# A change to a kernel

A Trainium2 kernel in Tile for eight cores. Each change is traced through the code before it is run; then its result is given, and at the end why.

## The inputs

From the reference program:

~~~python
kernel_name = 'mk_seq_preln_d1_jaxref_r4_86093f'
~~~

The reference program's inputs, by name, type and shape, before any split over the cores:

~~~text
L0_attn_hidden_states: bfloat16 [2, 2048, 256]
L0_attn_Wq: bfloat16 [256, 256]
L0_attn_bq: bfloat16 [256]
L0_attn_Wk: bfloat16 [256, 256]
L0_attn_bk: bfloat16 [256]
L0_attn_Wv: bfloat16 [256, 256]
L0_attn_bv: bfloat16 [256]
L0_attn_Ws: bfloat16 [256, 256]
L0_attn_bs: bfloat16 [256]
L0_ffn_Wg: bfloat16 [256, 8]
L0_ffn_bg: bfloat16 [8]
L0_ffn_W1: bfloat16 [8, 256, 1024]
L0_ffn_b1: bfloat16 [8, 1024]
L0_ffn_W2: bfloat16 [8, 1024, 256]
L0_ffn_b2: bfloat16 [8, 256]
~~~

## The kernel

This version passes the check below.

~~~python
import numpy as np
import concourse.bass as bass
from concourse import mybir
from concourse.masks import make_identity
from concourse.kernels.custom_comms.mesh import tile_mesh_allgather_device
BF = mybir.dt.bfloat16
F32 = mybir.dt.float32
I32 = mybir.dt.int32
AF = mybir.ActivationFunctionType
ALU = mybir.AluOpType
AX = mybir.AxisListType
ET = mybir.EngineType
EPS = 1e-5
NE = 8
def input_shard_spec():
    return {"L0_attn_hidden_states": (None, ("core_a", "core_b", "hbm"), None)}
def kernel(tc, ins, outs):
    nc = tc.nc
    x = ins["L0_attn_hidden_states"]
    out = outs[0]
    V, S, T, G, SY = nc.vector, nc.scalar, nc.tensor, nc.gpsimd, nc.sync
    from contextlib import ExitStack
    es = ExitStack()
    const = es.enter_context(tc.sbuf_pool(name="const", bufs=1))
    work = es.enter_context(tc.sbuf_pool(name="work", bufs=2))
    ppool = es.enter_context(tc.sbuf_pool(name="probs", bufs=4))
    psC = es.enter_context(tc.psum_pool(name="psC", bufs=1))
    psM = es.enter_context(tc.psum_pool(name="psM", bufs=2))
    psS = es.enter_context(tc.psum_pool(name="psS", bufs=2))
    def misc(shape, dt=F32):
        return psM.tile(shape, dt, tag="m", name="m")
    def score_tile(shape=(128, 2, 512), dt=F32):
        return psS.tile(list(shape), dt, tag="sc", name="sc")
    es.enter_context(tc.manual_schedule(engines={ET.PE, ET.Activation, ET.SP}))
    def after(inst, other, cls=mybir.DependencyClass.NoSync):
        tc.add_manual_dep(
            inst.ins, other.ins.name,
            mybir.DependencyInfo(cls, mybir.DependencyReason.DATA),
            reason="keeps the first exchange ahead")
    wraw = {}
    xt = [const.tile([128, 2, 256], BF, name=f"xt{b}") for b in range(2)]
    def load_x(b):
        SY.dma_start(out=xt[b][:], in_=x[b].rearrange("(p j) d -> p j d", j=2))
    def load_w(n, eng):
        t = const.tile([128, 2, 256], BF, name="raw" + n)
        eng.dma_start(out=t[:], in_=ins["L0_attn_" + n].rearrange("(a p) e -> p a e", p=128))
        wraw[n] = t
    load_x(0)
    load_w("Wk", S)
    ident = const.tile([128, 128], BF, name="ident")
    identf = const.tile([128, 128], F32, name="identf")
    make_identity(nc, ident[:])
    KA = [[const.tile([128, 8, 256], BF, name=f"KA{b}{r}") for r in range(2)] for b in range(2)]
    VA = [[const.tile([128, 8, 2, 8, 18], BF, name=f"VA{b}{r}") for r in range(2)] for b in range(2)]
    flat = lambda t: t[:].rearrange("p r f -> p r f") if len(t.shape) == 3 else t[:].rearrange("p r j h d -> p r (j h d)")
    cm = tc.collective(replica_groups=[list(range(8))], shared_outs=[flat(t) for b in range(2) for t in KA[b] + VA[b]], sems=8)
    cc = cm.__enter__()
    vraw = const.tile([8, 128], BF, name="vraw")
    V.memset(vraw[:], 0.0)
    for i, n in enumerate(("L0_attn_bk", "L0_attn_bq", "L0_attn_bs")):
        G.dma_start(out=vraw[2 * i : 2 * i + 2, :], in_=ins[n].rearrange("(a p) -> a p", p=128))
    load_w("Wv", SY)
    load_w("Wq", S)
    load_w("Ws", SY)
    load_x(1)
    hm = np.zeros((128, 12), np.float32)
    for p in range(128):
        hm[p, (p // 16) % 4] = 1.0
    hm[:, 4:12] = np.arange(8)
    hmask = const.tile([128, 12], F32, name="hmask")
    SY.dma_start(out=hmask[:], in_=nc.inline_tensor(hm, name="hm")[:])
    vl = [const.tile([128, 2, 2, 8, 18], BF, name=f"vl{b}") for b in range(2)]
    kl = [const.tile([128, 2, 256], BF, name=f"kl{b}") for b in range(2)]
    for b in range(2):
        V.memset(vl[b][:, :, :, :, 16:18], 1.0)
    w1 = [const.tile([128, 2, 1024], BF, name=f"w1_{e}") for e in range(NE)]
    w2 = [const.tile([128, 8, 256], BF, name=f"w2_{e}") for e in range(NE)]
    vecs = const.tile([128, 128], BF, name="vecs")
    bv_bc = const.tile([128, 256], BF, name="bv_bc")
    bg_bc = const.tile([128, NE], BF, name="bg_bc")
    wg_bf = const.tile([128, 2, NE], BF, name="wg_bf")
    b2 = const.tile([NE, 256], BF, name="b2")
    xr = const.tile([128, 4, 256], F32, name="xr")
    wg = const.tile([128, 2, NE], F32, name="wg")
    def late_loads():
        SY.dma_start(out=vecs[0:64, :], in_=ins["L0_ffn_b1"].rearrange("e (c p) -> (e c) p", p=128))
        SY.dma_start(out=bv_bc[:], in_=ins["L0_attn_bv"][:].partition_broadcast(128))
        SY.dma_start(out=bg_bc[:], in_=ins["L0_ffn_bg"][:].partition_broadcast(128))
        SY.dma_start(out=wg_bf[:], in_=ins["L0_ffn_Wg"].rearrange("(a p) e -> p a e", p=128))
        SY.dma_start(out=b2[:], in_=ins["L0_ffn_b2"][:, :])
        for c in range(4):
            G.tensor_tensor(xr[:, c, :], xt[c // 2][:, c % 2, :], bv_bc[:], ALU.add)
        G.tensor_copy(wg[:], wg_bf[:])
    def weight_loads(behind):
        for e in range(NE):
            i = SY.dma_start(out=w1[e][:], in_=ins["L0_ffn_W1"][e].rearrange("(a p) f -> p a f", p=128))
            if e == 0:
                after(i, behind, mybir.DependencyClass.Sync)
        for e in range(NE):
            SY.dma_start(out=w2[e][:], in_=ins["L0_ffn_W2"][e].rearrange("(c p) d -> p c d", p=128))
    warm = const.tile([128, 1], F32, name="warm")
    epst = const.tile([128, 1], F32, name="epst")
    V.memset(warm[:], 1.0)
    V.memset(epst[:], EPS)
    S.activation(warm[:], warm[:], AF.Sqrt)
    def rstd_of(mv, n, tag):
        ve = work.tile([128, n], F32, tag=tag + "ve", name="ve")
        V.tensor_scalar(ve[:], mv[:, :, 1], EPS, None, ALU.add)
        sh = work.tile([128, n], I32, tag=tag + "sh", name="sh")
        V.tensor_scalar(sh[:], ve[:].bitcast(I32), 1, None, ALU.logical_shift_right)
        yi = work.tile([128, n], I32, tag=tag + "yi", name="yi")
        V.tensor_scalar(yi[:], sh[:], -1.0, float(0x5F3759DF), ALU.mult, ALU.add)
        y = yi[:].bitcast(F32)
        for it in range(2):
            t = work.tile([128, n], F32, tag=tag + "t", name="t")
            V.tensor_tensor(t[:], ve[:], y, ALU.mult)
            V.scalar_tensor_tensor(t[:], t[:], -0.5, y, ALU.mult, ALU.mult)
            y2 = work.tile([128, n], F32, tag=tag + f"y{it}", name="y2")
            V.scalar_tensor_tensor(y2[:], t[:], 1.5, y, ALU.add, ALU.mult)
            y = y2[:]
        return y
    xnT = [const.tile([128, 2, 256], BF, name=f"xnT{b}") for b in range(2)]
    def ln(b):
        st = work.tile([128, 2, 6], F32, tag="st", name="st")
        mv = work.tile([128, 2, 2], F32, tag="mv", name="mv")
        for j in range(2):
            V.bn_stats(st[:, j, :], xt[b][:, j, :])
        for j in range(2):
            V.bn_aggr(mv[:, j, :], st[:, j, :])
        sd = work.tile([128, 2], F32, tag="sd", name="sd")
        S.activation(sd[:], mv[:, :, 1], AF.Sqrt, bias=epst[:])
        rs = work.tile([128, 2], F32, tag="rs", name="rs")
        V.reciprocal(rs[:], sd[:])
        xn = work.tile([128, 2, 256], BF, tag="xn", name="xn")
        for j in range(2):
            V.tensor_scalar(xn[:, j, :], xt[b][:, j, :], mv[:, j, 0:1], rs[:, j : j + 1], ALU.subtract, ALU.mult)
        return xn
    def prep_tr(b, xn):
        ps = misc([128, 2, 256], BF)
        for j in range(2):
            for eb in range(2):
                T.transpose(ps[:, eb, j * 128 : (j + 1) * 128], xn[:, j, eb * 128 : (eb + 1) * 128], ident[:])
        V.tensor_copy(xnT[b][:], ps[:])
    def prep_k(b):
        ps = misc([128, 2, 256])
        for rt in range(2):
            for eb in range(2):
                T.matmul(ps[:, rt, :], wT["Wk"][:, eb, rt * 128 : (rt + 1) * 128], xnT[b][:, eb, :], start=eb == 0, stop=eb == 1)
        S.activation(kl[b][:, 0, :], ps[:, 0, :], AF.Identity, bias=bk[:, 0:1])
        V.tensor_scalar(kl[b][:, 1, :], ps[:, 1, :], bk[:, 1:2], None, ALU.add)
    def prep_v(b):
        ps = misc([128, 2, 256])
        for j in range(2):
            for eb in range(2):
                T.matmul(ps[:, j, :], xnT[b][:, eb, j * 128 : (j + 1) * 128], wT["Wv"][:, eb, :], start=eb == 0, stop=eb == 1)
        for rt in range(2):
            V.tensor_copy(vl[b][:, rt, :, :, 0:16], ps[:, :, rt * 128 : (rt + 1) * 128].rearrange("p j (h d) -> p j h d", d=16))
    def exchange(i, dst, src):
        inc = cc.remote_dma_broadcast_einops(flat(dst), src, remote_sem=cc.sems[i], repeat="R p f -> S p R f")
        cc.wait_inc(cc.sems[i], inc, acquire=[flat(dst)])
    def send_k(b, r):
        exchange(4 * b + r, KA[b][r], kl[b][:, r, :])
    def send_v(b, r):
        exchange(4 * b + 2 + r, VA[b][r], vl[b][:, r].rearrange("p j h d -> p (j h d)"))
    qx, qps, qth = {}, {}, {}
    def prep_q_mm(c):
        ps = misc([128, 4, 128])
        for k, n in enumerate(("Wq", "Ws")):
            for rt in range(2):
                for eb in range(2):
                    T.matmul(ps[:, 2 * k + rt, :], wT[n][:, eb, rt * 128 : (rt + 1) * 128], xnT[c // 2][:, eb, (c % 2) * 128 : (c % 2 + 1) * 128], start=eb == 0, stop=eb == 1)
        qps[c] = ps
    def prep_q_act(c):
        ps = qps[c]
        th = work.tile([128, 2, 128], F32, tag="th", name="th", bufs=1)
        for rt in range(2):
            S.activation(th[:, rt, :], ps[:, 2 + rt, :], AF.Tanh, bias=hbs[:, rt : rt + 1], scale=0.5)
        q1 = work.tile([128, 2, 128], BF, tag="q1", name="q1")
        qm = work.tile([128, 2, 4, 128], BF, tag="qm", name="qm", bufs=1)
        t = work.tile([128, 2, 4, 128], BF, tag="qx", name="qx", bufs=4)
        s1 = work.tile([128, 2, 128], BF, tag="s1", name="s1")
        for rt in range(2):
            V.tensor_scalar(q1[:, rt, :], ps[:, rt, :], bq[:, rt : rt + 1], None, ALU.add)
        for j in range(4):
            V.tensor_scalar(qm[:, :, j, :], q1[:], hmask[:, j : j + 1], None, ALU.mult)
        for rt in range(2):
            V.tensor_scalar(s1[:, rt, :], th[:, rt, :], 0.05, 1.0, ALU.mult, ALU.add)
            last = V.tensor_tensor(t[:, rt], qm[:, rt], s1[:, rt : rt + 1, :].to_broadcast([128, 4, 128]), ALU.mult)
        qx[c] = t
        return last
    slots = [(c, g, j, rt) for c in range(4) for rt in range(2) for g in range(8) for j in range(2)]
    sc_tiles, p_tiles, accs = {}, {}, {}
    def emit_scores(k):
        c, g, j, rt = slots[k]
        ps = score_tile()
        for rg in range(2):
            sl = slice(64 * rg, 64 * rg + 64)
            T.matmul(ps[:, rg, :], KA[c // 2][rt][sl, g, j * 128 : (j + 1) * 128], qx[c][sl, rt, :, :], start=True, stop=True)
        sc_tiles[k] = ps
    def emit_exp(k):
        p = ppool.tile([128, 2, 512], BF, tag="p", name="p")
        S.activation(p[:], sc_tiles.pop(k)[:], AF.Exp, scale=0.25)
        p_tiles[k] = p
    def emit_ctx(k):
        c, g, j, rt = slots[k]
        if k % 32 == 0:
            accs[c] = [psC.tile([128, 16, 17], F32, tag=f"acc{h}", name=f"acc{h}") for h in range(2)]
        p = p_tiles.pop(k)
        for rg in range(2):
            for jj in range(4):
                h = rt * 8 + rg * 4 + jj
                for hf in range(2):
                    sl = slice(64 * hf, 64 * hf + 64)
                    last = T.matmul(
                        accs[c][hf][:, h, :],
                        p[sl, rg, jj * 128 : (jj + 1) * 128],
                        VA[c // 2][rt][sl, g, j, h - 8 * rt, 0:17],
                        start=(k % 32 == 0 and rg == 0 and jj == 0),
                        stop=(k % 32 == 31 and rg == 1 and jj == 3),
                        skip_group_check=True,
                    )
        return last
    x2, x2n, xm, xf, wt, acc, hpre, lg = {}, {}, {}, {}, {}, {}, {}, {}
    def post_norm(c):
        a0, a1 = accs.pop(c)
        cs = work.tile([128, 16, 17], F32, tag="cs", name="cs", bufs=1)
        V.tensor_copy(cs[:], a0[:])
        V.tensor_tensor(cs[:], cs[:], a1[:], ALU.add)
        rc = work.tile([128, 16], F32, tag="rc", name="rc")
        V.reciprocal(rc[:], cs[:, :, 16])
        t = work.tile([128, 16, 16], F32, tag="x2", name="x2")
        V.tensor_tensor(t[:], cs[:, :, 0:16], rc[:].unsqueeze(2).to_broadcast([128, 16, 16]), ALU.mult)
        tf = t[:].rearrange("p h d -> p (h d)")
        V.tensor_tensor(tf, tf, xr[:, c, :], ALU.add)
        x2[c] = tf
        st = work.tile([128, 6], F32, tag="st2", name="st2")
        V.bn_stats(st[:], tf)
        mv = work.tile([128, 1, 2], F32, tag="mv2", name="mv2")
        V.bn_aggr(mv[:, 0, :], st[:])
        rs = rstd_of(mv[:], 1, "m")
        n = work.tile([128, 256], F32, tag="x2n", name="x2n", bufs=1)
        V.tensor_scalar(n[:], tf, mv[:, 0, 0:1], rs[:, 0:1], ALU.subtract, ALU.mult)
        x2n[c] = n
    def post_tr(c):
        ps = misc([128, 2, 128])
        for eb in range(2):
            T.transpose(ps[:, eb, :], x2n[c][:, eb * 128 : (eb + 1) * 128], identf[:])
        f = work.tile([128, 2, 128], F32, tag="xf", name="xf")
        V.tensor_copy(f[:], ps[:])
        b = work.tile([128, 2, 128], BF, tag="xm", name="xm")
        V.tensor_copy(b[:], f[:])
        xf[c], xm[c] = f, b
    def gate_mm(c):
        ps = misc([128, NE])
        for eb in range(2):
            T.matmul(ps[:], xf[c][:, eb, :], wg[:, eb, :], start=eb == 0, stop=eb == 1)
        l = work.tile([128, NE], F32, tag="l", name="l")
        V.tensor_tensor(l[:], ps[:], bg_bc[:], ALU.add)
        m8 = work.tile([128, 8], F32, tag="m8", name="m8")
        V.max(m8[:], l[:])
        nmd = work.tile([128, 1], F32, tag="nmd", name="nmd")
        V.tensor_scalar(nmd[:], m8[:, 0:1], m8[:, 1:2], -0.5, ALU.add, ALU.mult)
        ix = work.tile([128, 8], mybir.dt.uint32, tag="ix", name="ix")
        V.max_index(ix[:], m8[:], l[:])
        fx = work.tile([128, 2], F32, tag="fx", name="fx")
        V.tensor_copy(fx[:], ix[:, 0:2])
        mk = work.tile([128, NE], F32, tag="mk", name="mk")
        V.tensor_scalar(mk[:], hmask[:, 4:12], fx[:, 0:1], 0.5, ALU.is_equal, ALU.mult)
        mk2 = work.tile([128, NE], F32, tag="mk2", name="mk2")
        V.tensor_scalar(mk2[:], hmask[:, 4:12], fx[:, 1:2], 0.5, ALU.is_equal, ALU.mult)
        V.tensor_tensor(mk[:], mk[:], mk2[:], ALU.add)
        lg[c] = (l, nmd, mk)
    def gate_act(c):
        l, nmd, mk = lg[c]
        ex = work.tile([128, NE], F32, tag="ex", name="ex")
        S.activation(ex[:], l[:], AF.Tanh, bias=nmd[:])
        w = const.tile([128, NE], F32, name=f"w{c}")
        V.scalar_tensor_tensor(w[:], ex[:], 1.0, mk[:], ALU.add, ALU.mult)
        wt[c] = w
    def post_b2(c):
        ps = misc([NE, 128])
        T.transpose(ps[:], wt[c][:], identf[:])
        wb = work.tile([NE, 128], BF, tag="wb", name="wb")
        V.tensor_copy(wb[:], ps[:])
        lg[c] = wb
    def post_b2b(c):
        ps2 = misc([128, 256])
        T.matmul(ps2[:], lg[c][:], b2[:], start=True, stop=True)
        a = const.tile([128, 256], F32, name=f"accum{c}")
        V.tensor_tensor(a[:], ps2[:], x2[c], ALU.add)
        acc[c] = a
    def w1_half(c, e, hf, full=False):
        if e == 0 and (hf == 0):
            hpre[c] = work.tile([128, NE, 8, 128], BF, tag="hpre", name="hpre", bufs=2)
        n = 8 if full else 4
        ps = score_tile((128, 8, 128)) if full else misc([128, 4, 128])
        f0 = 0 if full else hf * 4
        for f in range(n):
            for eb in range(2):
                T.matmul(ps[:, f, :], w1[e][:, eb, (f0 + f) * 128 : (f0 + f + 1) * 128], xm[c][:, eb, :], start=eb == 0, stop=eb == 1)
        V.tensor_tensor(
            hpre[c][:, e, f0 : f0 + n, :], ps[:],
            b1T[:, e * 8 + f0 : e * 8 + f0 + n].unsqueeze(2).to_broadcast([128, n, 128]), ALU.add)
    def gelu(c, e, n=2):
        v = hpre[c][:, e : e + n, :, :]
        S.activation(v, v, AF.Gelu)
    obs = {}
    def w2_exp(c, e):
        ps = misc([128, 256])
        for f in range(8):
            T.matmul(ps[:], hpre[c][:, e, f, :], w2[e][:, f, :], start=f == 0, stop=f == 7)
        dst = acc[c]
        if e == NE - 1:
            dst = obs[c] = work.tile([128, 256], BF, tag="ob", name="ob")
        V.scalar_tensor_tensor(dst[:], ps[:], wt[c][:, e : e + 1], acc[c][:], ALU.mult, ALU.add)
    every = const.tile([128, 4, 8, 256], BF, name="every")
    outv = out.rearrange("b (r p j) d -> b j p r d", r=8, j=2)
    def send(c):
        tile_mesh_allgather_device(tc, every[:, c, :, :], obs[c][:], "R p f -> S p R f", replica_groups=[list(range(8))])
        SY.dma_start(out=outv[c // 2, c % 2], in_=every[:, c, :, :])
    wT = {}
    def weight_T(n, eng):
        ps = score_tile((128, 2, 256), BF)
        for rb in range(2):
            for eb in range(2):
                T.transpose(ps[:, eb, rb * 128 : (rb + 1) * 128], wraw[n][:, rb, eb * 128 : (eb + 1) * 128], ident[:])
        t = const.tile([128, 2, 256], BF, name=n + "T")
        (S.copy if eng is S else V.tensor_copy)(t[:], ps[:])
        wT[n] = t
    xn0 = ln(0)
    weight_T("Wk", S)
    ps = misc([128, 8], BF)
    T.transpose(ps[:], vraw[:], ident[0:8, 0:8])
    vT = const.tile([128, 8], F32, name="vT")
    S.copy(vT[:], ps[:])
    bk, bq = vT[:, 0:2], vT[:, 2:4]
    prep_tr(0, xn0)
    prep_k(0)
    send_k(0, 0)
    weight_T("Wv", S)
    prep_v(0)
    send_v(0, 0)
    send_k(0, 1)
    send_v(0, 1)
    hbs = const.tile([128, 2], F32, name="hbs")
    V.tensor_scalar(hbs[:], vT[:, 4:6], 0.5, None, ALU.mult)
    xn1 = ln(1)
    weight_T("Wq", S)
    weight_T("Ws", V)
    prep_q_mm(0)
    S.activation(warm[:], warm[:], AF.Exp)
    prep_q_act(0)
    prep_tr(1, xn1)
    prep_k(1)
    for r in range(2):
        send_k(1, r)
    prep_v(1)
    for r in range(2):
        send_v(1, r)
    cm.__exit__(None, None, None)
    late_loads()
    make_identity(nc, identf[:])
    emit_scores(0)
    emit_scores(1)
    b1T = const.tile([128, 64], F32, name="b1T")
    def load_b1():
        ps = misc([128, 64], BF)
        T.transpose(ps[:], vecs[0:64, :], ident[0:64, 0:64])
        V.tensor_copy(b1T[:], ps[:])
    bg = {}
    def at(k, f, *a):
        bg.setdefault(k, []).append((f, a))
    for c in range(1, 4):
        at(c * 4, prep_q_mm, c)
        at(c * 4 + 2, prep_q_act, c)
    at(26, load_b1)
    for c in range(3):
        k0 = (c + 1) * 32
        at(k0 + 1, post_norm, c)
        at(k0 + 8, post_tr, c)
        at(k0 + 9, gate_mm, c)
        at(k0 + 12, gate_act, c)
        at(k0 + 14, post_b2, c)
        at(k0 + 16, post_b2b, c)
        for i in range(16):
            at(k0 + 10 + 2 * i if c < 2 else k0 + 13 + i, w1_half, c, i // 2, i % 2)
    kb = 32 * 3 + 10
    late = []
    for c in range(2):
        for e in range(0, NE, 2):
            at(kb, gelu, c, e)
            for ee in (e, e + 1):
                if c == 1 and ee >= 4:
                    late.append((c, ee))
                else:
                    at(kb, w2_exp, c, ee)
    at(kb, send, 0)
    for i, (c, ee) in enumerate(late):
        at(kb + 1 + i, w2_exp, c, ee)
    at(kb + 1 + len(late), send, 1)
    LAG = 1
    for k in range(128):
        if 2 <= k + 1 < 128:
            emit_scores(k + 1)
        emit_exp(k)
        if k >= LAG:
            last = emit_ctx(k - LAG)
            if k == LAG + 1:
                weight_loads(last)
        for f, a in bg.get(k, []):
            f(*a)
    for k in range(128 - LAG, 128):
        emit_ctx(k)
    post_norm(3)
    for e in range(0, NE, 2):
        gelu(2, e)
        w2_exp(2, e)
        w2_exp(2, e + 1)
        if e == 2:
            post_tr(3)
    for e in range(NE + 2):
        if e < NE:
            w1_half(3, e, 0, full=True)
        if e == 0:
            gate_mm(3)
        if 1 <= e <= NE:
            gelu(3, e - 1, 1)
        if e == 1:
            gate_act(3)
            post_b2(3)
            send(2)
        if e == 2:
            post_b2b(3)
        if e >= 2:
            w2_exp(3, e - 2)
    send(3)
    es.close()
~~~

## The check

Each version is built for the chip and then run in the instruction-level simulator with its race detector on. The run must end, and the outputs must be finite and agree with the reference within bounds. A version can fail by a data race, a semaphore race, a deadlock, NaN or inf, wrong values, a read of memory that it has not written, or a refusal by the build. The simulator fills memory that was never written with NaN and refuses most reads of bytes that still belong to an earlier tile. Tile gives a tile its slot at its first write; tiles of one tag take their slots in the order in which the code first writes them, while other ready work may be reordered; a deadlock over slots is found when the kernel is built. The race detector takes semaphore waits and drains, with what follows from them, as order. Queue order serves between TensorE's matmuls and transposes, except in the row-tile case below; on another engine it does not order a compute instruction's write after an earlier compute instruction's read, whatever the distance. It also counts as data races, when nothing orders them, two engines on one PSUM bank and 32-partition quadrant, reads included; two matmuls from different row tiles of one tiling mode into one bank and quadrant; and two Pool instructions in which different Q7 cores both read or both write the same 16 partitions, the cores being counted from each operand's start partition. A wait on an engine's compute instruction covers its earlier compute instructions. Most reads of SBUF or PSUM bytes last written under another tensor's name are refused, padding included.

## Change 1, to the kernel above

~~~diff
--- before.py
+++ after.py
@@ -11,6 +11,7 @@
 AX = mybir.AxisListType
 ET = mybir.EngineType
 EPS = 1e-5
+LIMIT = 60.0
 NE = 8
 def input_shard_spec():
     return {"L0_attn_hidden_states": (None, ("core_a", "core_b", "hbm"), None)}
@@ -52,8 +53,9 @@
     make_identity(nc, ident[:])
     KA = [[const.tile([128, 8, 256], BF, name=f"KA{b}{r}") for r in range(2)] for b in range(2)]
     VA = [[const.tile([128, 8, 2, 8, 18], BF, name=f"VA{b}{r}") for r in range(2)] for b in range(2)]
+    NK = const.tile([128, 8, 2], F32, name="NK")
     flat = lambda t: t[:].rearrange("p r f -> p r f") if len(t.shape) == 3 else t[:].rearrange("p r j h d -> p r (j h d)")
-    cm = tc.collective(replica_groups=[list(range(8))], shared_outs=[flat(t) for b in range(2) for t in KA[b] + VA[b]], sems=8)
+    cm = tc.collective(replica_groups=[list(range(8))], shared_outs=[flat(t) for b in range(2) for t in KA[b] + VA[b]] + [NK[:]], sems=9)
     cc = cm.__enter__()
     vraw = const.tile([8, 128], BF, name="vraw")
     V.memset(vraw[:], 0.0)
@@ -63,16 +65,20 @@
     load_w("Wq", S)
     load_w("Ws", SY)
     load_x(1)
-    hm = np.zeros((128, 12), np.float32)
+    hm = np.zeros((128, 20), np.float32)
     for p in range(128):
         hm[p, (p // 16) % 4] = 1.0
     hm[:, 4:12] = np.arange(8)
-    hmask = const.tile([128, 12], F32, name="hmask")
+    for p in range(128):
+        hm[p, 12 + p // 16] = 1.0
+    hmask = const.tile([128, 20], F32, name="hmask")
     SY.dma_start(out=hmask[:], in_=nc.inline_tensor(hm, name="hm")[:])
     vl = [const.tile([128, 2, 2, 8, 18], BF, name=f"vl{b}") for b in range(2)]
     kl = [const.tile([128, 2, 256], BF, name=f"kl{b}") for b in range(2)]
     for b in range(2):
         V.memset(vl[b][:, :, :, :, 16:18], 1.0)
+    hb = const.tile([128, 8], BF, name="hb")
+    V.tensor_copy(hb[:], hmask[:, 12:20])
     w1 = [const.tile([128, 2, 1024], BF, name=f"w1_{e}") for e in range(NE)]
     w2 = [const.tile([128, 8, 256], BF, name=f"w2_{e}") for e in range(NE)]
     vecs = const.tile([128, 128], BF, name="vecs")
@@ -187,7 +193,76 @@
             V.tensor_scalar(s1[:, rt, :], th[:, rt, :], 0.05, 1.0, ALU.mult, ALU.add)
             last = V.tensor_tensor(t[:, rt], qm[:, rt], s1[:, rt : rt + 1, :].to_broadcast([128, 4, 128]), ALU.mult)
         qx[c] = t
-        return last
+        qs = work.tile([128, 2, 128], BF, tag="qs", name="qs", bufs=1)
+        V.tensor_tensor(qs[:], q1[:], s1[:], ALU.mult)
+        V.tensor_tensor(qsq[:, :, c * 128 : (c + 1) * 128], qs[:], qs[:], ALU.mult)
+    ksq = [const.tile([128, 2, 256], BF, name=f"ksq{b}") for b in range(2)]
+    qsq = const.tile([128, 2, 512], BF, name="qsq")
+    slow = const.tile([128, 4, 256], BF, name="slow")
+    use = const.tile([128, 256], mybir.dt.uint16, name="use")
+    V.memset(use[:], 0)
+    nk = const.tile([128, 2], F32, name="nk")
+    def guard_norms():
+        for b in range(2):
+            G.tensor_tensor(ksq[b][:], kl[b][:], kl[b][:], ALU.mult)
+        ps = misc([128, 2, 8, 8])
+        for rt in range(2):
+            for j in range(4):
+                T.matmul(ps[:, 0, 4 * rt + j, :], ksq[j // 2][:, rt, (j % 2) * 128 : (j % 2 + 1) * 128], hb[:], start=True, stop=True)
+                T.matmul(ps[:, 1, 4 * rt + j, :], qsq[:, rt, j * 128 : (j + 1) * 128], hb[:], start=True, stop=True)
+        V.tensor_reduce(nk[:], ps[:].rearrange("p k a h -> p k (a h)"), AX.X, ALU.max)
+        inc = cc.remote_dma_broadcast_einops(NK[:], nk[:], remote_sem=cc.sems[8], repeat="R p f -> S p R f")
+        cc.wait_inc(cc.sems[8], inc, acquire=[NK[:]])
+        cm.__exit__(None, None, None)
+    flag = const.tile([1, 1], I32, name="flag")
+    def guard_flag():
+        g2 = work.tile([128, 2], F32, tag="g2", name="g2")
+        V.tensor_reduce(g2[:], NK[:].rearrange("p r k -> p k r"), AX.X, ALU.max)
+        ps = misc([1, 2, 128])
+        for k in range(2):
+            T.transpose(ps[:, k, :], g2[:, k : k + 1], identf[:])
+        m = work.tile([1, 2], F32, tag="gm", name="gm")
+        V.tensor_reduce(m[:], ps[:], AX.X, ALU.max)
+        V.tensor_scalar(flag[:], m[:, 0:1], m[:, 1:2], (4.0 * LIMIT) ** 2, ALU.mult, ALU.is_le)
+    def slow_rows(c, h):
+        rt, rg, jj = h // 8, (h % 8) // 4, h % 4
+        sl = slice(64 * rg, 64 * rg + 64)
+        K, VV = KA[c // 2][rt], VA[c // 2][rt]
+        sc = []
+        mx = work.tile([128, 2], F32, tag="mx", name="mx")
+        for a in range(2):
+            ps = score_tile()
+            for i in range(2):
+                T.matmul(ps[:, i, :], qx[c][sl, rt, jj, :], K[sl, 4 * a + 2 * i : 4 * a + 2 * i + 2, :], start=True, stop=True)
+            V.tensor_reduce(mx[:, a : a + 1], ps[:].rearrange("p a f -> p (a f)"), AX.X, ALU.max)
+            sc.append(ps)
+        nm = work.tile([128, 1], F32, tag="nm", name="nm")
+        V.tensor_scalar(nm[:], mx[:, 0:1], mx[:, 1:2], -0.25, ALU.max, ALU.mult)
+        pT = []
+        for a in range(2):
+            p = ppool.tile([128, 2, 512], BF, tag="p", name="p")
+            S.activation(p[:], sc[a][:], AF.Exp, bias=nm[:], scale=0.25)
+            pt = misc([128, 8, 128], BF)
+            pf = p[:].rearrange("p a f -> p (a f)")
+            for i in range(8):
+                T.transpose(pt[:, i, :], pf[:, i * 128 : (i + 1) * 128], ident[:])
+            q = ppool.tile([128, 8, 128], BF, tag="p", name="p")
+            V.tensor_copy(q[:], pt[:])
+            pT.append(q)
+        ac = misc([128, 17])
+        for a in range(2):
+            for i in range(8):
+                T.matmul(ac[:], pT[a][:, i, :], VV[:, 4 * a + i // 2, i % 2, h % 8, 0:17], start=a == 0 and i == 0, stop=a == 1 and i == 7)
+        rc = work.tile([128, 1], F32, tag="src", name="src")
+        V.reciprocal(rc[:], ac[:, 16:17])
+        V.tensor_scalar(slow[:, c, h * 16 : (h + 1) * 16], ac[:, 0:16], rc[:], None, ALU.mult)
+    def guard():
+        fast = nc.values_load(flag[0:1, 0:1], min_val=0, max_val=1)
+        with tc.If(fast == 0, preferred_fallthrough_block=False):
+            V.memset(use[:], 1)
+            for c in range(4):
+                for h in range(16):
+                    slow_rows(c, h)
     slots = [(c, g, j, rt) for c in range(4) for rt in range(2) for g in range(8) for j in range(2)]
     sc_tiles, p_tiles, accs = {}, {}, {}
     def emit_scores(k):
@@ -231,6 +306,7 @@
         t = work.tile([128, 16, 16], F32, tag="x2", name="x2")
         V.tensor_tensor(t[:], cs[:, :, 0:16], rc[:].unsqueeze(2).to_broadcast([128, 16, 16]), ALU.mult)
         tf = t[:].rearrange("p h d -> p (h d)")
+        V.copy_predicated(tf, use[:], slow[:, c, :])
         V.tensor_tensor(tf, tf, xr[:, c, :], ALU.add)
         x2[c] = tf
         st = work.tile([128, 6], F32, tag="st2", name="st2")
@@ -313,11 +389,11 @@
         if e == NE - 1:
             dst = obs[c] = work.tile([128, 256], BF, tag="ob", name="ob")
         V.scalar_tensor_tensor(dst[:], ps[:], wt[c][:, e : e + 1], acc[c][:], ALU.mult, ALU.add)
-    every = const.tile([128, 4, 8, 256], BF, name="every")
+    every = const.tile([128, 2, 8, 256], BF, name="every")
     outv = out.rearrange("b (r p j) d -> b j p r d", r=8, j=2)
     def send(c):
-        tile_mesh_allgather_device(tc, every[:, c, :, :], obs[c][:], "R p f -> S p R f", replica_groups=[list(range(8))])
-        SY.dma_start(out=outv[c // 2, c % 2], in_=every[:, c, :, :])
+        tile_mesh_allgather_device(tc, every[:, c % 2, :, :], obs[c][:], "R p f -> S p R f", replica_groups=[list(range(8))])
+        SY.dma_start(out=outv[c // 2, c % 2], in_=every[:, c % 2, :, :])
     wT = {}
     def weight_T(n, eng):
         ps = score_tile((128, 2, 256), BF)
@@ -357,7 +433,6 @@
     prep_v(1)
     for r in range(2):
         send_v(1, r)
-    cm.__exit__(None, None, None)
     late_loads()
     make_identity(nc, identf[:])
     emit_scores(0)
@@ -374,6 +449,9 @@
         at(c * 4, prep_q_mm, c)
         at(c * 4 + 2, prep_q_act, c)
     at(26, load_b1)
+    at(16, guard_norms)
+    at(20, guard_flag)
+    at(31, guard)
     for c in range(3):
         k0 = (c + 1) * 32
         at(k0 + 1, post_norm, c)
~~~

### Trace

**Step 1. The hunks, in order.**
- `LIMIT = 60.0` is a constant.
- `NK` [128,8,2] F32 (64 B) joins `shared_outs`; `sems` goes 8→9.
- `hm`/`hmask` grow from 12 to 20 columns. `hb` [128,8] BF is copied from columns 12:20.
- `prep_q_act` drops its return value and adds `qs` (bufs=1) and a write of `qsq`.
- New const tiles: `ksq0/1`, `qsq`, `slow`, `use`, `nk`, `flag`.
- `guard_norms` uses one `misc` tile, `cc.sems[8]`, and now closes `cm`.
- `guard_flag` uses one `misc` tile and writes `flag`.
- `slow_rows` uses tags `sc`, `p`, `m` and writes `slow`.
- `guard` loads `flag` and opens an `If` holding 64 calls of `slow_rows`.
- `post_norm` gains `V.copy_predicated(tf, use[:], slow[:, c, :])`.
- `every` shrinks from 4 to 2 blocks, indexed `c % 2`.
- The early `cm.__exit__` goes; the three guards are placed at k=16, 20, 31.

**Step 2. Constants and masks.** `hm[p, 12 + p // 16]` reaches column 12+7=19, the last of 20. The old columns keep their indices. `hb` is read after the `hmask` DMA under a tile dependency. Values 0 and 1 are exact in bf16.

**Step 3. Norms.** Is `qsq` complete at k=16? `prep_q_act` runs for c=0 before the loop and for c=1,2,3 at k=6, 10, 14, so all four 128-column blocks exist. `kl[b]` is read by Pool from SBUF, which is legal. The `misc` tile is 2·8·8·4 = 512 B in one bank. Each matmul is its own group with `start=True, stop=True` and K=128. Clearing bits of the bank harms nothing, because no other group there is still accumulating. The reduce gives [128,2], with one PSUM input.

**Step 4. Ninth semaphore.** `cc.sems[8]` is the ninth of `sems=9`; sems 0 to 7 are used by the `4*b+r` and `4*b+2+r` exchanges. `NK` is written remotely and acquired before `guard_flag` reads it. `cm` stays open until k=16, while `send` first runs at k=106, so the output all-gathers come after the close. What the collective object does with ordinary work inside it is not printed.

**Step 5. Flag.** `g2` is [128,2] F32. Each column is transposed with `identf` to [1,128] and reduced, and the product of the two is compared with 240². `m[:, 0:1]` and `m[:, 1:2]` are both F32 pointer scalars or inputs on one partition. `flag` becomes 0 or 1 in I32, matching `min_val=0, max_val=1`.

**Step 6. Space.** `every` gives back 8192 B per partition. Added are ksq 2048, qsq 2048, slow 2048, use 512, qs 512 and some small tiles, which come to less than 8192. The sum shrinks.

**Step 7. PSUM total.** `acc0` and `acc1` are 16·17·4 = 1088 B, one bank each: 2 banks. `psM` with bufs=2 takes 2 banks. `psS` with bufs=2 has 2·512 F32 = 4 KiB per partition in each slot, two banks each: 4 banks. The sum is 8, all that the Trainium skill's PSUM page gives a partition. So tag `sc` has exactly two slots.

**Step 8. What holds the `sc` slots when `guard` is emitted?** The loop at a middle trip, k=31:
- `emit_scores(32)` writes score tile 32.
- `emit_exp(31)` reads and pops tile 31.
- `emit_ctx(30)` follows.
- Then `bg[31]` runs `guard()`.

Tile 32 is written, and its only reader, `emit_exp(32)`, is emitted at k=32, after the whole `If`. So one `sc` slot is occupied on entry. The other becomes free once exp 31 finishes.

**Step 9. How many `sc` slots does `slow_rows` need at once?** For c=0, h=0:
- a=0: `ps = score_tile()`, matmuls into both banks, reduce into `mx[:, 0:1]`, then `sc.append(ps)`. This takes the slot tile 31 left.
- a=1: another `score_tile()`, first written by its matmul. It needs a second slot.
- Is a=0's tile released by then? Its last reader is `S.activation(p[:], sc[a][:], AF.Exp, bias=nm[:], ...)`, and `nm` is computed from `mx[:, 0:1]` and `mx[:, 1:2]`. So that exp needs a=1's reduce, hence a=1's matmul. The a=0 tile cannot be freed first.

The a=1 matmul therefore has only tile 32's slot to wait for, and that slot's release depends on `emit_exp(32)`.

**Step 10. Could exp 32 go ahead of the block?** `tc.manual_schedule(engines={ET.PE, ET.Activation, ET.SP})` fixes PE and Activation to written order. On Activation, exp 32 stands after the 128 slow exps of the block. Further, instructions inside a Tile `If` form a discrete unit that outside ones cannot be interleaved with. The cycle is: a=1 matmul → release of tile 32 → exp 32 → end of the `If` → slow exp a=0 → `nm` → a=1 matmul. Whether the branch would be taken at run time does not matter, because slots are allocated when the kernel is built and the block is traced regardless.

**Step 11. The other tags in the block.** Tag `p`, bufs=4: p(31) is live until `emit_ctx(31)` at k=32. Then p, q for a=0 and p, q for a=1 follow. The a=0 `p` is released after its transposes, so p(31), q0, p1, q1 make exactly 4. That fits. Tag `m`: `load_b1` at k=26 has been evacuated; `pt` is released by its copy, `ac` by the last `tensor_scalar`. Two slots suffice.

**Step 12. `copy_predicated`.** `slow` is written only inside the `If`. With the branch not taken, its bytes are unwritten NaN fill, and `use` is 0 everywhere, so the values are not selected. Whether the simulator objects to the read itself, or the builder to the F32/uint16/bf16 mix, the printed lines do not show. Any such run-time read comes only after a successful build.

**Step 13. `every` reuse.** Block 0 is sent for c=0 at k=106 and for c=2 after the loop. Local reads by the output DMA are tracked by Tile. A peer's write for c=2 arriving before this core has finished its c=0 store rests on `tile_mesh_allgather_device`, whose lines are not shown.

**Step 14. Weighing.** The slot cycle at k=31 is certain on every schedule and is found at build, ahead of the possible run-time concerns in steps 12 and 13. An operand refusal at tracing could come earlier, but no printed line shows one. The forecast is a deadlock over tag `sc`: two slots, one held by score tile 32 across the `If`, and two needed inside it.

Verdict before the run: it deadlocks (chance of passing: 6 in 100).

### Result

The version deadlocked.

~~~text
concourse.bass_interp.DeadlockException: Deadlock detected!
Tile sc_1173 (needed by I-1170, BassTileConditionalBlock from kernel.py::261) is waiting for a slot of tag 'sc' (without tag= or offset=, a tile's tag is its name) of pool 'psS' (bufs=2); only 1 of that tag's slots is held (by sc_1135), but this control-flow block can't start until as many are free as its body uses.
If the tiles on a line above must be live at the same time, raise bufs= for their tag or give some of them another tag.
Core 0, ins I-4821, InstMatmult from kernel.py::273 deadlocked waiting for instruction I-4769, InstMatmult from kernel.py::236 to start in instruction I-4821
Core 0, ins I-4821, InstMatmult from kernel.py::273 deadlocked waiting for instruction I-1170, BassTileConditionalBlock from kernel.py::261 to start in instruction I-4821
Core 0, ins I-4822, InstMatmult from kernel.py::273 deadlocked waiting for instruction I-4769, InstMatmult from kernel.py::236 to start in instruction I-4822
Core 0, ins I-4822, InstMatmult from kernel.py::273 deadlocked waiting for instruction I-4821, InstMatmult from kernel.py::273 to start in instruction I-4822
Core 0, ins I-4824, InstActivation from kernel.py::277 deadlocked waiting for instruction I-1170, BassTileConditionalBlock from kernel.py::261 to start in instruction I-4824
Core 0, ins I-4824, InstActivation from kernel.py::277 deadlocked waiting for instruction I-4799, InstTensorCopy from kernel.py::250 to start in instruction I-4824
Core 0, ins I-4825, InstMatmult from kernel.py::289 deadlocked waiting for instruction I-4822, InstMatmult from kernel.py::273 to start in instruction I-4825
Core 0, ins I-4826, InstMatmult from kernel.py::289 deadlocked waiting for instruction I-4825, InstMatmult from kernel.py::289 to start in instruction I-4826
Core 0, ins I-4827, InstMatmult from kernel.py::289 deadlocked waiting for instruction I-4826, InstMatmult from kernel.py::289 to start in instruction I-4827
[cut]
~~~

## Trying a fix

Steps 8 to 10 found this. Message: `sc_1135` is the held score tile 32, `sc_1173` the tile block I-1170 (line 261) lacks. The block needs both `sc` slots free, so scores 32 must follow `guard`; ctx 31 moves ahead to free tag `p` likewise.

~~~diff
--- before.py
+++ after.py
@@ -200,4 +200,5 @@
     qsq = const.tile([128, 2, 512], BF, name="qsq")
     slow = const.tile([128, 4, 256], BF, name="slow")
+    V.memset(slow[:], 0.0)
     use = const.tile([128, 256], mybir.dt.uint16, name="use")
     V.memset(use[:], 0)
@@ -479,13 +480,17 @@
     LAG = 1
     for k in range(128):
-        if 2 <= k + 1 < 128:
+        if 2 <= k + 1 < 128 and k != 31:
             emit_scores(k + 1)
         emit_exp(k)
-        if k >= LAG:
+        if k >= LAG and k != 32:
             last = emit_ctx(k - LAG)
             if k == LAG + 1:
                 weight_loads(last)
+        if k == 31:
+            emit_ctx(31)
         for f, a in bg.get(k, []):
             f(*a)
+        if k == 31:
+            emit_scores(32)
     for k in range(128 - LAG, 128):
         emit_ctx(k)
~~~

Exp 31 and ctx 31 now precede the block and scores 32 follow it, so two `sc`, four `p` and two `m` slots can be free on entry. Each slot is still emitted once. The memset of `slow` covers the read in `copy_predicated` when the branch is not taken, which the deadlock hid. The long collective and the reuse of `every` remain untested and weigh most. Chance of passing: 70 in 100.

The patched version passed the check.

The run confirms that the block starts with no tile of `sc` held; the patched version was not run on a chip. It cures the fault for the check. "must follow `guard`" is too strong: putting `emit_exp(32)` ahead of `guard` would also free the `sc` slot. It would leave tile 32 of tag `p` held on entry, though, and that order was not run. The overlap of scores 32 with exp 31 is given up, branch taken or not. Neither the move of ctx 31 nor the memset of `slow` was tested alone, so neither is proven necessary. The printed result does not show which way `flag` came out, so the pass does not show that the body of the `If` computes the right values.

## Why change 1 failed

The deciding rule is in the message: a control-flow block "can't start until as many are free as its body uses". It is applied at build, whichever way `flag` would come out. In the starting kernel the same look-ahead was safe because no control-flow block lay between a score tile and its exp.

On a chip. The build stops while the instructions are being ordered, so no program exists and nothing reaches a chip.

The trace in hindsight. Steps 8 to 10 decided it. One link is misplaced: step 10 begins the cycle "a=1 matmul → release of tile 32", and step 9 gives a=0 the slot that tile 31 left. By the message the whole block cannot start until two slots are free, so a=0 does not run either.

Step 11's "That fits" counts p(31), q0, p1, q1 as they live. Under the entry rule three free slots may not be enough; the message does not decide it, and the patched version enters with all four free.

Step 12's unwritten `slow` was not run in the failing version, and the patched version clears it, so whether that read would be refused stays open. `copy_predicated` itself, with its mix of dtypes, passed unchanged. Steps 4 and 13 rested on unprinted lines; the patched version keeps both places and passed.

To carry over. When an `If` is placed between a tile's first write and its last reader under a manual schedule, as in a software-pipelined loop, count for each pool tag the tiles still awaiting a reader after the block that its body does not use, add the slots for the tiles that the body uses, at most `bufs`, and compare with `bufs`.
